# A change to a kernel

A Trainium2 kernel in raw Bass. Each change is traced through the code before it is run; then its result is given, and at the end why.

## The inputs

From the reference program:

~~~python
kernel_name = 'mk_decoder_postln_d1_seqx_r8_0eec67'
~~~

The reference program's inputs, by name, type and shape:

~~~text
x: float32 [1, 1024, 128]
ctx_1024: float32 [1, 6404, 128]
mask_Bx1xSxS2_fk0: float32 [1, 1, 1024, 6404]
L0_attn_wq: float32 [128, 128]
L0_attn_bq: float32 [128]
L0_attn_wk: float32 [128, 128]
L0_attn_bk: float32 [128]
L0_attn_wv: float32 [128, 128]
L0_attn_bv: float32 [128]
L0_attn_wo: float32 [128, 128]
L0_attn_bo: float32 [128]
L0_xattn_Wq: float32 [128, 128]
L0_xattn_bq: float32 [128]
L0_xattn_Wk: float32 [128, 128]
L0_xattn_bk: float32 [128]
L0_xattn_Wv: float32 [128, 128]
L0_xattn_bv: float32 [128]
L0_xattn_Wo: float32 [128, 128]
L0_xattn_bo: float32 [128]
L0_ffn_Wg: float32 [128, 8]
L0_ffn_W1: float32 [8, 128, 176]
L0_ffn_W2: float32 [8, 128, 176]
L0_ffn_W3: float32 [8, 176, 128]
L0_ffn_Ws1: float32 [128, 352]
L0_ffn_Ws2: float32 [128, 352]
L0_ffn_Ws3: float32 [352, 128]
~~~

## The kernel

This version passes the check below. Parts that the changes do not touch are left out, as marked.

~~~python
from contextlib import ExitStack
import numpy as np
import concourse.bass as bass
from concourse import mybir
F32 = mybir.dt.float32
BF16 = mybir.dt.bfloat16
I32 = mybir.dt.int32
ALU = mybir.AluOpType
ACT = mybir.ActivationFunctionType
AX = mybir.AxisListType
P = 128
BANK = 512
T = 1024
D = 128
H = 16
HD = D // H
PAIRS = H // 2
QT = T // P
HALVES = T // BANK
LC = 6404
NC_ = -(-LC // P)
LP = NC_ * P
CH = [(c, min(BANK, LP - c)) for c in range(0, LP, BANK)]
E, HE, HS = 8, 176, 352
HID = E * HE + HS
FCH = [(c, min(P, HID - c)) for c in range(0, HID, P)]
FORDER = [j for j, (c, _) in enumerate(FCH) if c >= E * HE] + [j for j, (c, _) in enumerate(FCH) if c < E * HE]
NEXP = sum(c < E * HE for c, _ in FCH)
SCALE = float(1.0 / np.sqrt(np.float32(HD)))
MASKED = -1.0e9
EPS = 1e-5
SPREAD = 60.0
VW = HD + 1
# ... lines 34 to 39 left out
RING = 6
class Plan:
    def __init__(self, name, tiles, slots, causal):
        self.name, self.tiles, self.slots, self.causal = name, tiles, slots, causal
# ... lines 44 to 47 left out
        self.ring = RING if self.n % RING == 0 else 4
        assert self.n % slots == 0 and self.n % self.ring == 0
        self.groups = [(a, list(range(k, min(k + 2, tiles)))) for a in range(2) for k in range(0, tiles, 2)]
        self.per_head = len(self.groups) // 2
    def group_of(self, s):
        a, kt = self.steps[s]
        return a * self.per_head + kt // 2
    def last_step(self, g):
        a, kts = self.groups[g]
# ... lines 57 to 61 left out
SELF = Plan("self", T // P, 2, True)
CROSS = Plan("cross", NC_, 3, False)
def build(nc, A, out):
    ctx = ExitStack()
    with ctx:
        def sb(name, shape, dt=F32):
            return ctx.enter_context(nc.sbuf_tensor(name, shape, dt))
        def dram(name, shape, dt):
            return nc.dram_tensor(name, shape, dt)
        sems = {}
        def sem(name):
            if name not in sems:
                sems[name] = ctx.enter_context(nc.semaphore(name))
            return sems[name]
        class Chain:
            def __init__(self, eng, name):
                self.eng, self.sem, self.n = eng, sem(name), 0
            def link(self, ins):
                self.n += 1
                ins.then_inc(self.sem, 1)
                self.eng.wait_ge(self.sem, self.n)
        ps = ctx.enter_context(nc.psum_tensor("ps", [P, 8, BANK], F32))
        flat = ps[:, :, :].rearrange("p b n -> p (b n)")
        region_k = sb("region_k", [P, LP])
        region_m = sb("region_m", [P, LP])
        ctxT = region_k
        kT_cross = region_m
        kst = {"cross": region_k[:, :].bitcast(BF16), "self": sb("kst_self", [P, 2 * T], BF16)[:, :]}
        qs = sb("qs", [P, H, T], BF16)
        ring = sb("ring", [P, RING, T])
        vx = {"self": sb("vx_self", [P, H, SELF.tiles, VW]), "cross": sb("vx_cross", [P, H, CROSS.tiles, VW])}
        vh = [sb(f"vh{a}", [P, NC_, VW]) for a in range(2)]
        oev = [sb(f"oev{a}", [P, HALVES, BANK]) for a in range(2)]
        PIECE = LP // PAIRS
        spare = ring[:, 4:6, :].rearrange("p s n -> p (s n)")
        kp_tmp = spare[:, 0:PIECE]
        kp = spare[:, PIECE:PIECE + 3 * PIECE // 2].bitcast(BF16).rearrange("p (i n) -> p i n", i=3)
        qp = sb("qp", [P, 3, T], BF16)
        kp_self = spare[:, 0:3 * T // 2].bitcast(BF16).rearrange("p (i n) -> p i n", i=3)
        qT = {"self": sb("qT_self", [P, T]), "cross": sb("qT_cross", [P, T])}
        kT_self = sb("kT_self", [P, T])
        xT = sb("xT", [P, T])
        xn = sb("xn", [P, QT, D])
        yn = sb("yn", [P, QT, D])
        w = {n: sb("w_" + n, [P, D]) for n in ("q1", "k1", "v1", "o1", "q2", "k2", "v2", "o2")}
        bcol = {n: sb("b_" + n, [P, 1]) for n in ("q1", "k1", "q2", "k2")}
        brow = {n: sb("b_" + n, [P, D]) for n in ("v1", "o1", "v2", "o2")}
        ident = sb("ident", [P, P])
        identb = sb("identb", [P, P], BF16)
        trib = sb("trib", [P, P], BF16)
        hblk = sb("hblk", [P, H])
        ext = {n: sb("ext_" + n, [P, 2]) for n in ("self", "cross")}
# ... lines 114 to 120 stand in the diff
        st = sb("st", [P, QT, 6])
        mv = sb("mv", [P, QT, 2])
        rstd = sb("rstd", [P, QT])
        wg = sb("wg", [P, E])
        tri8 = sb("tri8", [P, E, E])
        lg = sb("lg", [P, QT, E])
        mx8 = sb("mx8", [P, QT])
# ... lines 128 to 139 stand in the diff
            n = pl.name
            scored, exped, valued = sem(n + "_scored"), sem(n + "_exped"), sem(n + "_valued")
            evicted, vh_ready, k_loaded = sem(n + "_evicted"), sem(n + "_vh_ready"), sem(n + "_k_loaded")
            def scores(p, first, s):
                a, kt = pl.steps[s]
                slot = s % pl.slots
                if not (first and s < pl.slots):
# ... lines 147 to 149 left out
                keys = kst[n][:, bass.ds((p % 2) * pl.width + kt * P, P)]
                for x in pl.halves(kt):
                    q0 = pl.first_query(kt, x)
                    queries = lambda lo, hi: qs[:, bass.ds(2 * p + a, 1), lo:hi].rearrange("p h n -> p (h n)")
                    at = 2 * slot * BANK
                    if pl.causal and q0 == kt * P:
                        pe.matmul(flat[:, at + q0:at + q0 + P], identb[:, :], trib[:, :], start=True, stop=False)
                        last = pe.matmul(flat[:, at + q0:at + q0 + P], keys, queries(q0, q0 + P), start=False, stop=True)
                        q0 += P
                    if q0 < (x + 1) * BANK:
                        last = pe.matmul(flat[:, at + q0:at + (x + 1) * BANK], keys, queries(q0, (x + 1) * BANK),
                                         start=True, stop=True)
                last.then_inc(scored, 1)
            def values(p, first, gi):
                a, kts = pl.groups[gi]
# ... lines 165 to 189 left out
            for gi in range(len(pl.groups)):
                if pl.last_step(gi) + pl.lag >= pl.n:
                    values(PAIRS - 1, False, gi)
        def exponentials(act, pl):
            n = pl.name
            scored, exped, valued = sem(n + "_scored"), sem(n + "_exped"), sem(n + "_valued")
            def pair(p, first):
                for s in range(pl.n):
                    a, kt = pl.steps[s]
                    slot, q0 = s % pl.slots, pl.first_query(kt, pl.halves(kt)[0])
                    before = s - pl.ring
                    if before >= 0:
                        act.wait_ge(valued, g(p, len(pl.groups), pl.group_of(before) + 1))
                    elif not first:
                        act.wait_ge(valued, g(p - 1, len(pl.groups), pl.group_of(before + pl.n) + 1))
                    act.wait_ge(scored, g(p, pl.n, s + 1))
                    act.activation(ring[:, s % pl.ring, q0:], flat[:, 2 * slot * BANK + q0:2 * (slot + 1) * BANK],
                                   ACT.Exp).then_inc(exped, 1)
            pair(0, True)
            with act.Fori(1, PAIRS) as p:
                pair(p, False)
        def evict(dve, pl, p, first, a):
            n = pl.name
            dve.wait_ge(sem(n + "_valued"), g(p, len(pl.groups), (a + 1) * pl.per_head))
            if not first:
                dve.wait_ge(sem(f"{n}_stored{a}"), g(p, 64, 0))
            for x in range(HALVES):
                dve.tensor_copy(oev[a][:, x, :], ps[:, 6 + x, :]).then_inc(sem(n + "_evicted"), 1)
        def head_values(pool, pl, then=lambda p: None):
            n = pl.name
            def pair(p, first):
                for a in range(2):
                    if not first:
                        pool.wait_ge(sem(n + "_valued"), g(p - 1, len(pl.groups), (a + 1) * pl.per_head))
                    pool.tensor_copy(vh[a][:, 0:pl.tiles, :],
                                     vx[n][:, bass.ds(2 * p + a, 1), :, :].rearrange("p h t c -> p (h t) c"))\
                        .then_inc(sem(n + "_vh_ready"), 1)
                then(p)
            pair(0, True)
            with pool.Fori(1, PAIRS) as p:
                pair(p, False)
        def load_keys(sp, pl, p):
            n = pl.name
            for a in range(2):
                row = STACK * a
                for part in range(3):
                    terms = [i for i in range(NTERM) if KPART[i] == part]
                    src = kscr[n][bass.ds(2 * p + a, 1), part]
                    src = bass.AP(src.tensor, src.offset, [[0, len(terms)], [pl.width, HD], [1, pl.width]])
                    sp.dma_start(kst[n][row:row + HD * len(terms), bass.ds((p % 2) * pl.width, pl.width)], src)\
                        .then_inc(sem(n + "_k_loaded"), 16)
                    row += HD * len(terms)
        def store_heads(sp, pl):
            n = pl.name
            def pair(p, first, last):
                if not last:
                    if not first:
                        sp.wait_ge(sem(n + "_scored"), g(p, pl.n, 0))
# ... lines 248 to 261 left out
            for a in range(2):
                sp.wait_ge(sem(f"{n}_stored{a}"), g(PAIRS, 64, 0))
            for part in range(2):
                skip = P if pl.causal and part else 0
                for i, (row, step) in enumerate(((0, T), (HD, 0))):
                    src = bass.AP(oscr[n], (part * H * VW + row) * T + skip, [[VW * T, H], [step, HD], [1, T - skip]])
                    sp.dma_start(ring[:, 2 * i + part, skip:], src).then_inc(sem(n + "_gathered"), 16)
# ... lines 269 to 273 left out
        def queries_pe(pe, n, wq):
            for x in range(HALVES):
                last = pe.matmul(ps[:, x, :], wq[:, :], xT[:, x * BANK:(x + 1) * BANK], start=True, stop=True)
            last.then_inc(sem(n + "_q_projected"), 1)
# ... lines 278 to 284 left out
        def queries_dve(dve, ch, n, bq):
            dve.wait_ge(sem(n + "_q_projected"), 1)
            ch.link(dve.tensor_scalar(qT[n][:, :], flat[:, 0:T], bq[:, :], SCALE, ALU.add, ALU.mult))
            split(dve, ch, qT[n][:, :], [qp[:, i, :] for i in range(3)], ring[:, 1, :]).then_inc(sem(n + "_q_split"), 1)
        def bounds_dve(dve, ch, n):
# ... lines 290 to 296 left out
            dve.tensor_tensor(ring[:, 2, :], ring[:, 0, :], ring[:, 2, :], ALU.subtract).then_inc(sem(n + "_bound_terms"), 2)
            dve.wait_ge(sem(n + "_bounds"), 1)
            dve.tensor_scalar(shift[:, :], flat[0:H, 0:T], -1.0, None, ALU.mult).then_inc(sem(n + "_shift"), 1)
            dve.wait_ge(sem(n + "_bounds"), 2)
            ch.link(dve.tensor_scalar(inr[:, :], flat[0:H, 2 * BANK:2 * BANK + T], SPREAD, None, ALU.is_le))
            dve.tensor_reduce(good[0:H, GOOD[n]:GOOD[n] + 1], inr[:, :], AX.X, ALU.add).then_inc(sem(n + "_ranged"), 1)
        def queries_sp(sp, n):
            sp.wait_ge(sem(n + "_q_split"), 1)
            for part in range(3):
                src = bass.AP(qscr[n], part * HD * T, [[3 * HD * T, H], [T, HD], [1, T]])
# ... lines 307 to 310 left out
            for a in range(2):
                row, t = STACK * a, 0
                while t < NTERM:
# ... lines 314 to 316 left out
                    src = qscr[n][a:H:2, 0:m].rearrange("h r d n -> h (r d) n").rearrange("h r n -> r h n")
                    sp.dma_start(qs[row:row + m * HD, a:H:2, :], src).then_inc(sem(n + "_q_loaded"), 16)
                    row, t = row + m * HD, t + m
            sp.wait_ge(sem(n + "_shift"), 1)
            sp.dma_start(sscr[n][:, :], shift[:, :]).then_inc(sem(n + "_shift_stored"), 16)
            sp.wait_ge(sem(n + "_shift_stored"), 16)
            for a in range(2):
                row = STACK * a + SHIFT_ROW
# ... lines 325 to 341 stand in the diff
            dve.wait_ge(sem(n + "_y"), 1)
            ch.link(dve.tensor_tensor(yn[:, :, :].rearrange("p t c -> p (t c)"), flat[:, 0:T],
                                      xn[:, :, :].rearrange("p t c -> p (t c)"), ALU.add))
            for t in range(QT):
                last = dve.bn_stats(st[:, t, :], yn[:, t, :])
            ch.link(last)
            for t in range(QT):
                last = dve.bn_aggr(mv[:, t, :], st[:, t, :])
            ch.link(last)
            dve.tensor_scalar(rstd[:, :], mv[:, :, 1], EPS, None, ALU.add).then_inc(sem(n + "_var"), 1)
            dve.wait_ge(sem(n + "_std"), 1)
            ch.link(dve.reciprocal(rstd[:, :], rstd[:, :]))
            for t in range(QT):
                dve.tensor_scalar(dst[:, t, :], yn[:, t, :], mv[:, t, 0:1], rstd[:, t:t + 1], ALU.subtract, ALU.mult)\
                    .then_inc(sem(n + "_normed"), 1)
        def norm_act(act, n):
            act.wait_ge(sem(n + "_var"), 1)
            act.activation(rstd[:, :], rstd[:, :], ACT.Sqrt).then_inc(sem(n + "_std"), 1)
        def turn_pe(pe, n, src):
            for t in range(QT):
                pe.wait_ge(sem(n + "_normed"), t + 1)
                last = pe.transpose(ps[:, 2 + t // 4, t % 4 * P:(t % 4 + 1) * P], src[:, t, :], ident[:, :])
            last.then_inc(sem(n + "_turned"), 1)
# ... lines 365 to 375 stand in the diff
            for part in range(3):
                sp.dma_start(bass.AP(kscr["self"], part * HD * T, [[3 * HD * T, H], [T, HD], [1, T]]), kp_self[:, part, :])\
                    .then_inc(sem("self_k_stored"), 16)
            sp.wait_ge(sem("self_k_stored"), 48)
            sp.wait_ge(sem("stacks_cleared"), 3)
            for a in range(2):
                for b in range(2):
                    row = STACK * a + SHIFT_ROW
                    sp.dma_start(kst["self"][row:row + 1, b * T:(b + 1) * T], A["c_ones"][:, 0:T]).then_inc(sem("kfix_self"), 16)
            load_keys(sp, SELF, 0)
            queries_sp(sp, "self")
        def hbuf(i):
            return ring[:, i % 4, 0:BANK]
        @block.sync
        def _(sp):
            ld = lambda dst, src, s: sp.dma_start(dst, src).then_inc(sem(s), 16)
            ld(xT[:, :], A["xT"], "ld_xT")
            for n in ("q1", "k1", "v1"):
                ld(w[n][:, :], A["w_" + n], "ld_" + n)
            for n in ("q1", "k1"):
                ld(bcol[n][:, :], A["b_" + n], "ld_bcol")
            ld(brow["v1"][:, :], bass.AP(A["b_v1"].tensor, 0, [[0, P], [1, D]]), "ld_brow1")
            for i, n in enumerate(("hblk", "trib", "identb", "ident")):
                ld({"hblk": hblk, "trib": trib, "identb": identb, "ident": ident}[n][:, :], A["c_" + n], "ld_const")
            for n in ("k2", "v2"):
                ld(w[n][:, :], A["w_" + n], "ld_kv2")
            ld(bcol["k2"][:, :], A["b_k2"], "ld_kv2")
            ld(brow["v2"][:, :], bass.AP(A["b_v2"].tensor, 0, [[0, P], [1, D]]), "ld_kv2")
            queries_sp_self(sp)
            store_heads(sp, SELF)
# ... lines 406 to 411 left out
            for b in range(2):
                for a in range(2):
                    row = STACK * a + SHIFT_ROW
                    sp.dma_start(kst["cross"][row:row + 1, b * LP:(b + 1) * LP], A["c_ones"]).then_inc(sem("kfix_cross"), 16)
                    sp.dma_start(kst["cross"][row + 1:row + 4, b * LP:(b + 1) * LP], mscr[:, :]).then_inc(sem("kfix_cross"), 16)
# ... lines 417 to 422 stand in the diff
            for j, (c, m) in enumerate(FCH[:NEXP]):
                r = 0
# ... lines 425 to 431 stand in the diff
            sp.wait_ge(sem("stored"), 16)
# ... lines 433 to 440 stand in the diff
                ld(w[n][:, :], A["w_" + n], "ld_late")
            ld(bcol["q2"][:, :], A["b_q2"], "ld_late")
            for n in ("o1", "o2"):
                ld(brow[n][:, :], bass.AP(A["b_" + n].tensor, 0, [[0, P], [1, D]]), "ld_late")
            ld(wg[:, :], A["wg"], "ld_late")
            ld(tri8[:, :, :], bass.AP(A["c_tri8"].tensor, 0, [[0, P], [E, E], [1, E]]), "ld_late")
            pool.memset(kst["self"], 0.0).then_inc(sem("stacks_cleared"), 1)
            pool.memset(qs[:, :, :], 0.0).then_inc(sem("q_zeroed"), 1)
            pool.wait_ge(sem("q_zeroed"), 1)
            for a in range(2):
                r = STACK * a + 32
                pool.memset(qs[r:r + 32, a:H:2, :], 1.0).then_inc(sem("stacks_cleared"), 1)
                pool.wait_ge(sem("stacks_cleared"), a + 2)
            for i, n in enumerate(("self", "cross")):
# ... lines 455 to 460 stand in the diff
                    pool.dma_start(bass.AP(kscr["cross"], p * PIECE + part * HD * LP, [[3 * HD * LP, H], [LP, HD], [1, PIECE]]),
                                   kp[:, part, :]).then_inc(sem("k_stored"), 16)
            head_values(pool, SELF, store_key_piece)
            pool.wait_ge(sem("ctx_projected"), len(CH) * 2)
# ... lines 465 to 475 stand in the diff
            pe.wait_ge(sem("ld_q1"), 16)
            queries_pe(pe, "self", w["q1"])
            pe.wait_ge(sem("ld_k1"), 16)
            for x in range(HALVES):
                last = pe.matmul(ps[:, 2 + x, :], w["k1"][:, :], xT[:, x * BANK:(x + 1) * BANK], start=True, stop=True)
            last.then_inc(sem("self_k_projected"), 1)
            pe.wait_ge(sem("ld_v1"), 16)
            for t in range(QT):
                last = pe.matmul(ps[:, 4 + t // 4, t % 4 * P:(t % 4 + 1) * P], xT[:, t * P:(t + 1) * P], w["v1"][:, :],
                                 start=True, stop=True)
            last.then_inc(sem("self_v_projected"), 1)
            pe.wait_ge(sem("ld_kv2"), 64)
            pe.wait_ge(sem("self_v_ready"), 1)
            for i, (c, m) in enumerate(CH):
# ... lines 490 to 496 stand in the diff
                if i:
                    pe.wait_ge(sem("cross_v_ready"), i)
                for t in range(m // P):
                    last = pe.matmul(ps[:, 5, t * P:(t + 1) * P], ctxT[:, c + t * P:c + (t + 1) * P], w["v2"][:, :],
                                     start=True, stop=True)
                last.then_inc(sem("ctx_projected"), 1)
            pe.wait_ge(sem("sums_cleared"), 1)
            pe.wait_ge(sem("self_q_loaded"), 16 * QLOADS)
            pe.wait_ge(sem("kfix_self"), 64)
# ... lines 506 to 512 stand in the diff
            bounds_pe(pe, "cross")
            pe.wait_ge(sem("cross_q_loaded"), 16 * QLOADS)
# ... lines 515 to 521 stand in the diff
                last = pe.matmul(ps[:, 4, t * E:(t + 1) * E], xT[:, t * P:(t + 1) * P], wg[:, :], start=True, stop=True)
            last.then_inc(sem("routed"), 1)
            pe.wait_ge(sem("ld_ffn"), 48)
            def hidden(i):
                j, x = UNITS[i]
                c, m = FCH[j]
# ... lines 528 to 531 left out
                for k, wk in enumerate((w1, w2)):
                    last = pe.matmul(ps[0:m, 2 * (i % 3) + k, :], wk[:, c:c + m], xT[:, x * BANK:(x + 1) * BANK],
                                     start=True, stop=True)
                last.then_inc(sem("hidden"), 1)
            def down(i):
                j, x = UNITS[i]
                c, m = FCH[j]
                if j >= NEXP:
                    pe.wait_ge(sem("gated"), i + 1)
                else:
                    pe.wait_ge(sem("activated"), i + 1 - 2 * (len(FCH) - NEXP))
                pe.matmul(ps[:, 6 + x, :], w3[0:m, j, :], hbuf(i)[0:m, :], start=j == FORDER[0],
# ... lines 544 to 547 left out
            for t in range(QT):
                last = pe.transpose(ps[0:E, 4 + t // 4, t % 4 * P:(t % 4 + 1) * P], sel[:, t, :], ident[:, :])
# ... lines 550 to 555 left out
            for t in range(QT):
                last = pe.transpose(ps[:, t // 4, t % 4 * P:(t % 4 + 1) * P], ring[:, 5, t * P:(t + 1) * P], ident[:, :])
            last.then_inc(sem("ffn_y"), 1)
        @block.scalar
        def _(act):
# ... lines 561 to 566 stand in the diff
            for i, (j, x) in enumerate(UNITS):
                m = FCH[j][1]
                act.wait_ge(sem("hidden"), i + 1)
                if i >= 4:
                    act.wait_ge(sem("down"), i - 3)
                act.activation(hbuf(i)[0:m, :], ps[0:m, 2 * (i % 3), :], ACT.Silu).then_inc(sem("silued"), 1)
            norm_act(act, "ffn")
        @block.vector
        def _(dve):
            ch = Chain(dve, "dve_chain")
            ch.link(dve.memset(good[:, :], 0.0))
            dve.memset(ps[:, 6:8, :], 0.0).then_inc(sem("sums_cleared"), 1)
            dve.wait_ge(sem("ld_bcol"), 32)
            queries_dve(dve, ch, "self", bcol["q1"])
            dve.wait_ge(sem("self_k_projected"), 1)
            ch.link(dve.tensor_scalar(kT_self[:, :], flat[:, 2 * BANK:2 * BANK + T], bcol["k1"][:, :], None, ALU.add))
            split(dve, ch, kT_self[:, :], [kp_self[:, i, :] for i in range(3)], ring[:, 1, :]).then_inc(sem("self_k_split"), 1)
# ... lines 584 to 586 left out
            for t in range(QT):
                last = dve.tensor_tensor(vx["self"][:, :, t, 0:HD],
# ... lines 589 to 595 left out
            for i, (c, m) in enumerate(CH):
                dve.wait_ge(sem("ctx_projected"), 2 * i + 1)
                dve.tensor_scalar(kT_cross[:, c:c + m], ps[:, 4, 0:m], bcol["k2"][:, :], None, ALU.add).then_inc(sem("k_evicted"), 1)
# ... lines 599 to 601 left out
                    last = dve.tensor_tensor(vx["cross"][:, :, 4 * i + t, 0:HD],
                                             ps[:, 5, t * P:(t + 1) * P].rearrange("p (h d) -> p h d", d=HD),
                                             brow["v2"][:, :].rearrange("p (h d) -> p h d", d=HD), ALU.add)
                last.then_inc(sem("cross_v_ready"), 1)
            dve.wait_ge(sem("ld_mk"), 16)
            ch.link(dve.tensor_scalar(mku[:, :], mk[:, :], MASKED, None, ALU.mult))
            split(dve, ch, mku[:, :], [mkp[:, i, :] for i in range(3)], mku[:, :]).then_inc(sem("mask_split"), 1)
            W = LP // 8
            dve.wait_ge(sem("k_evicted"), len(CH))
            for p in range(PAIRS):
# ... lines 612 to 622 left out
                n = min(W, LC - c)
                dve.tensor_reduce(extc[:, 0, p:p + 1], kT_cross[:, c:c + n], AX.X, ALU.max).then_inc(sem("extrema"), 1)
                dve.tensor_reduce(extc[:, 1, p:p + 1], kT_cross[:, c:c + n], AX.X, ALU.min).then_inc(sem("extrema"), 1)
                evict(dve, SELF, p, p == 0, 1)
            dve.wait_ge(sem("extrema"), 2 * PAIRS)
            ch.link(dve.tensor_reduce(ext["cross"][:, 0:1], extc[:, 0, :], AX.X, ALU.max))
            ch.link(dve.tensor_reduce(ext["cross"][:, 1:2], extc[:, 1, :], AX.X, ALU.min))
            dve.wait_ge(sem("ld_x"), 16)
            dve.wait_ge(sem("ld_late"), 16 * 8)
            for t in range(QT):
                last = dve.tensor_tensor(xn[:, t, :], xn[:, t, :], brow["o1"][:, :], ALU.add)
            ch.link(last)
            dve.wait_ge(sem("self_valued"), g(PAIRS, len(SELF.groups), 0))
            dve.memset(ring[:, 1, 0:P], 0.0)
            ch.link(dve.memset(ring[:, 3, 0:P], 0.0))
            normalise_heads(dve, ch, "self")
            norm_dve(dve, ch, "self", xn)
            turn_dve(dve, "self")
            queries_dve(dve, ch, "cross", bcol["q2"])
            bounds_dve(dve, ch, "cross")
# ... lines 643 to 654 stand in the diff
            ch.link(dve.tensor_copy(lg[:, :, :].rearrange("p t e -> p (t e)"), ps[:, 4, 0:QT * E]))
            lj = bass.AP(lg, 0, [[QT * E, P], [E, QT], [0, E], [1, E]])
            le = bass.AP(lg, 0, [[QT * E, P], [E, QT], [1, E], [0, E]])
            low = bass.AP(tri8, 0, [[E * E, P], [0, QT], [E, E], [1, E]])
            ch.link(dve.tensor_tensor(rk[0], lj, le, ALU.is_ge))
            ch.link(dve.tensor_tensor(rk[0], rk[0], low, ALU.mult))
            ch.link(dve.tensor_tensor(rk[1], lj, le, ALU.is_gt))
            ch.link(dve.tensor_tensor(rk[0], rk[0], rk[1], ALU.max))
            ch.link(dve.tensor_reduce(sel[:, :, :], rk[0], AX.X, ALU.add))
            ch.link(dve.tensor_reduce(mx8[:, :], lg[:, :, :], AX.X, ALU.max))
            ch.link(dve.tensor_scalar(sel[:, :, :], sel[:, :, :], 2.0, None, ALU.is_lt))
            dve.tensor_tensor(lg[:, :, :], lg[:, :, :], bass.AP(mx8, 0, [[QT, P], [1, QT], [0, E]]), ALU.subtract)\
                .then_inc(sem("logits_shifted"), 1)
            dve.wait_ge(sem("logits_exped"), 1)
            ch.link(dve.tensor_tensor(sel[:, :, :], sel[:, :, :], lg[:, :, :], ALU.mult))
            ch.link(dve.tensor_reduce(mx8[:, :], sel[:, :, :], AX.X, ALU.add))
            ch.link(dve.reciprocal(mx8[:, :], mx8[:, :]))
            dve.tensor_tensor(sel[:, :, :], sel[:, :, :], bass.AP(mx8, 0, [[QT, P], [1, QT], [0, E]]), ALU.mult)\
                .then_inc(sem("sel_ready"), 1)
            dve.wait_ge(sem("wT_turned"), 1)
            dve.tensor_copy(wT[:, :], flat[0:E, 4 * BANK:4 * BANK + T]).then_inc(sem("wT_ready"), 1)
            for i, (j, x) in enumerate(UNITS):
                m = FCH[j][1]
                h = hbuf(i)[0:m, :]
                dve.wait_ge(sem("silued"), i + 1)
# ... lines 680 to 690 stand in the diff
            norm_dve(dve, ch, "ffn", yn)
def kernel(**inputs):
    import numpy as _np
    import ml_dtypes as _ml
    import concourse.bacc as _bacc
    from concourse import mybir as _mybir
    from concourse.bass_utils import run_bass_kernel_spmd as _run
    i = {k: _np.asarray(v) for k, v in inputs.items()}
    bf = _ml.bfloat16
    f = _np.float32
    ctx = _np.zeros((LP, D), f)
    ctx[:LC] = i["ctx_1024"][0]
    mask = _np.ones((T, LP), f)
    mask[:, :LC] = i["mask_Bx1xSxS2_fk0"][0, 0]
    cat = lambda a, s: _np.concatenate([_np.transpose(i[a], (1, 0, 2)).reshape(D, E * HE), i[s]], 1)
    w3 = _np.zeros((len(FCH) * P, D), f)
    w3[:HID] = _np.concatenate([i["L0_ffn_W3"].reshape(E * HE, D), i["L0_ffn_Ws3"]], 0)
    arrays = {
        "x": i["x"], "xT": i["x"][0].T, "ctxT": ctx.T, "mask": mask,
        "w_q1": i["L0_attn_wq"], "w_k1": i["L0_attn_wk"], "w_v1": i["L0_attn_wv"], "w_o1": i["L0_attn_wo"],
        "w_q2": i["L0_xattn_Wq"].T, "w_k2": i["L0_xattn_Wk"].T, "w_v2": i["L0_xattn_Wv"].T, "w_o2": i["L0_xattn_Wo"].T,
        "b_q1": i["L0_attn_bq"][:, None], "b_k1": i["L0_attn_bk"][:, None],
        "b_q2": i["L0_xattn_bq"][:, None], "b_k2": i["L0_xattn_bk"][:, None],
        "b_v1": i["L0_attn_bv"][None], "b_o1": i["L0_attn_bo"][None],
        "b_v2": i["L0_xattn_bv"][None], "b_o2": i["L0_xattn_bo"][None],
        "wg": i["L0_ffn_Wg"], "w1": cat("L0_ffn_W1", "L0_ffn_Ws1"), "w2": cat("L0_ffn_W2", "L0_ffn_Ws2"),
        "w3": w3.reshape(len(FCH), P, D).transpose(1, 0, 2),
# ... lines 718 to 723 stand in the diff
    sent, args = {}, {}
    for name, a in arrays.items():
        a = _np.ascontiguousarray(a)
        sent[f"in_{name}"] = a
        args[name] = nc.dram_tensor(f"in_{name}", a.shape, _mybir.dt.from_np(a.dtype), kind="ExternalInput").ap()
    out = nc.dram_tensor("out_0", (1, T, D), _mybir.dt.float32, kind="ExternalOutput").ap()
# ... lines 730 to 733 left out
~~~

## The check

Each version is built for the chip and then run in the instruction-level simulator with its race detector on. The run must end, and the outputs must be finite and agree with the reference within bounds. A version can fail by a data race, a semaphore race, a deadlock, NaN or inf, wrong values, a read of memory that it has not written, or a refusal by the build. The simulator fills memory that was never written with NaN and refuses most reads of bytes that still belong to an earlier tile. The race detector takes semaphore waits and drains, with what follows from them, as order. Queue order serves between TensorE's matmuls and transposes, except in the row-tile case below; on another engine it does not order a compute instruction's write after an earlier compute instruction's read, whatever the distance. It also counts as data races, when nothing orders them, two engines on one PSUM bank and 32-partition quadrant, reads included; two matmuls from different row tiles of one tiling mode into one bank and quadrant; and two Pool instructions in which different Q7 cores both read or both write the same 16 partitions, the cores being counted from each operand's start partition. A wait on an engine's compute instruction covers its earlier compute instructions. Most reads of SBUF or PSUM bytes last written under another tensor's name are refused, padding included.

## Change 1, to the kernel above

~~~diff
--- before.py
+++ after.py
@@ -114,7 +114,7 @@
         extc = sb("extc", [P, 2, 8])
         shift = sb("shift", [H, T], BF16)
         inr = sb("inr", [H, T])
-        good = sb("good", [P, 48])
+        good = sb("good", [P, 72])
         mk = sb("mk", [P, NC_])
         mku = sb("mku", [P, NC_])
         mkp = sb("mkp", [P, 3, NC_], BF16)
@@ -128,12 +128,23 @@
         rk = [spare[:, i * QT * E * E:(i + 1) * QT * E * E].rearrange("p (t e j) -> p t e j", e=E, j=E) for i in range(2)]
         sel = sb("sel", [P, QT, E])
         wT = sb("wT", [E, T])
+        ones = sb("ones", [P, 1])
+        goods = sb("goods", [P, 2])
+        held = sb("held", [1, 4])
+        flag = sb("flag", [1, 1], I32)
+        stat = sb("stat", [P, 4])
+        MW = -(-LC // 8)
+        MPIECES = [(c, min(MW, LC - c)) for c in range(0, LC, MW)]
+        MCOLS = len(MPIECES)
+        mchk = [kst["self"].bitcast(F32), yn[:, :, :].rearrange("p t c -> p (t c)")]
+        row0 = region_m[:, 0:LC]
         qscr = {n: dram("qscr_" + n, [H, 3, HD, T], BF16) for n in ("self", "cross")}
         kscr = {"self": dram("kscr_self", [H, 3, HD, T], BF16), "cross": dram("kscr_cross", [H, 3, HD, LP], BF16)}
         sscr = {n: dram("sscr_" + n, [H, T], BF16) for n in ("self", "cross")}
         mscr = dram("mscr", [3, LP], BF16)
         oscr = {n: dram("oscr_" + n, [2, H, VW, T], F32) for n in ("self", "cross")}
         wscr = dram("wscr", [E, T], F32)
+        kTscr = dram("kTscr", [P, LP], F32)
         block = ctx.enter_context(nc.Block())
         g = lambda pair, per, off: pair * per + off
         def scores_and_values(pe, pl):
@@ -325,17 +336,19 @@
                 sp.dma_start(qs[row:row + 1, a:H:2, :], bass.AP(sscr[n], a * T, [[0, 1], [2 * T, PAIRS], [1, T]]))\
                     .then_inc(sem(n + "_q_loaded"), 16)
         QLOADS = 2 * 3 + 2
-        GOOD = {"self": 0, "cross": 1}
+        LOADED = 4
+        GOOD = {"self": 0, "cross": 1, "mask_sign": 2, "mask_rows": 4}
+        HOLD = 2 * H * T + T * LC + LP
         def normalise_heads(dve, ch, n):
             dve.wait_ge(sem(n + "_gathered"), 64)
             ch.link(dve.tensor_tensor(ring[:, 2, :], ring[:, 2, :], ring[:, 3, :], ALU.add))
             ch.link(dve.reciprocal(ring[:, 2, :], ring[:, 2, :]))
             ch.link(dve.tensor_tensor(ring[:, 0, :], ring[:, 0, :], ring[:, 1, :], ALU.add))
             dve.tensor_tensor(ring[:, 0, :], ring[:, 0, :], ring[:, 2, :], ALU.mult).then_inc(sem(n + "_heads"), 1)
-        def project_out(pe, n, wo):
+        def project_out(pe, n, wo, heads):
             pe.wait_ge(sem(n + "_heads"), 1)
             for t in range(QT):
-                last = pe.matmul(ps[:, t // 4, t % 4 * P:(t % 4 + 1) * P], ring[:, 0, t * P:(t + 1) * P], wo[:, :],
+                last = pe.matmul(ps[:, t // 4, t % 4 * P:(t % 4 + 1) * P], heads[:, t * P:(t + 1) * P], wo[:, :],
                                  start=True, stop=True)
             last.then_inc(sem(n + "_y"), 1)
         def norm_dve(dve, ch, n, dst):
@@ -365,11 +378,108 @@
         def turn_dve(dve, n):
             dve.wait_ge(sem(n + "_turned"), 1)
             dve.tensor_copy(xT[:, :], flat[:, 2 * BANK:2 * BANK + T]).then_inc(sem(n + "_xT"), 1)
+        srow = qs[:, :, :].rearrange("p h n -> p (h n)").bitcast(F32)
+        mrow = [ring[:, :, :].rearrange("p s n -> p (s n)"), oev[0][:, :, :].rearrange("p x n -> p (x n)")]
+        MR = RING * T
+        heads_g = oev[1][:, :, :].rearrange("p x n -> p (x n)")
+        probT = xT[:, :].rearrange("p (b n) -> p b n", b=2)
+        qhead, orow = w["q1"], w["k1"]
+        keys_of = {"gself": T, "gcross": LC}
+        def key_chunks(n):
+            return [(c, min(BANK, keys_of[n] - c)) for c in range(0, keys_of[n], BANK)]
+        def key_groups(pl):
+            return [list(range(k, min(k + 4, pl.tiles))) for k in range(0, pl.tiles, 4)]
+        def general_pe(pe, n, pl, kT, q):
+            chunks, groups = key_chunks(n), key_groups(pl)
+            with pe.Fori(0, QT) as qt:
+                with pe.Fori(0, H) as h:
+                    it = qt * H + h
+                    pe.wait_ge(sem(n + "_qhead"), it + 1)
+                    for c, (k0, m) in enumerate(chunks):
+                        if c >= 4:
+                            pe.wait_ge(sem(n + "_masked"), it * len(chunks) + c - 3)
+                        pe.matmul(ps[:, c % 4, 0:m], qhead[:, :], kT[:, k0:k0 + m], start=True, stop=True)\
+                            .then_inc(sem(n + "_scored"), 1)
+                    pe.wait_ge(sem(n + "_exped"), it + 1)
+                    def turn(i):
+                        if i >= 2:
+                            pe.wait_ge(sem(n + "_probT"), it * len(groups) + i - 1)
+                        for j, kt in enumerate(groups[i]):
+                            last = pe.transpose(ps[:, 4 + i % 2, j * P:(j + 1) * P], srow[:, kt * P:(kt + 1) * P], ident[:, :])
+                        last.then_inc(sem(n + "_turned_p"), 1)
+                    turn(0)
+                    for i, kts in enumerate(groups):
+                        if i + 1 < len(groups):
+                            turn(i + 1)
+                        pe.wait_ge(sem(n + "_probT"), it * len(groups) + i + 1)
+                        for j, kt in enumerate(kts):
+                            last = pe.matmul(ps[:, 6, 0:HD], probT[:, i % 2, j * P:(j + 1) * P],
+                                             vx[pl.name][:, bass.ds(h, 1), kt, 0:HD].rearrange("p h d -> p (h d)"),
+                                             start=kt == 0, stop=kt == pl.tiles - 1)
+                        last.then_inc(sem(n + "_summed"), 1)
+                pe.wait_ge(sem(n + "_headed"), (qt + 1) * H)
+                pe.transpose(ps[:, 7, 0:P], orow[:, :], ident[:, :]).then_inc(sem(n + "_turned_o"), 1)
+        def general_act(act, n, pl):
+            groups = key_groups(pl)
+            with act.Fori(0, QT) as qt:
+                with act.Fori(0, H) as h:
+                    it = qt * H + h
+                    act.wait_ge(sem(n + "_maxed"), it + 1)
+                    act.activation(srow[:, 0:keys_of[n]], srow[:, 0:keys_of[n]], ACT.Exp, bias=stat[:, 1:2],
+                                   accum_out=stat[:, 2:3]).then_inc(sem(n + "_exped"), 1)
+                    for i, kts in enumerate(groups):
+                        act.wait_ge(sem(n + "_turned_p"), it * len(groups) + i + 1)
+                        if i >= 2:
+                            act.wait_ge(sem(n + "_summed"), it * len(groups) + i - 1)
+                        act.activation(probT[:, i % 2, 0:len(kts) * P], ps[:, 4 + i % 2, 0:len(kts) * P], ACT.Copy)\
+                            .then_inc(sem(n + "_probT"), 1)
+        def general_dve(dve, n, pl, q, factor):
+            chunks, groups = key_chunks(n), key_groups(pl)
+            with dve.Fori(0, QT) as qt:
+                with dve.Fori(0, H) as h:
+                    it = qt * H + h
+                    dve.tensor_scalar(qhead[:, :], q[:, bass.ds(qt * P, P)], hblk[:, bass.ds(h, 1)], None, ALU.mult)\
+                        .then_inc(sem(n + "_qhead"), 1)
+                    dve.wait_ge(sem(n + "_mask_in"), (qt + 1) * 32)
+                    for c, (k0, m) in enumerate(chunks):
+                        mask = mrow[0][:, k0:k0 + m] if k0 < MR else mrow[1][:, k0 - MR:k0 - MR + m]
+                        dve.wait_ge(sem(n + "_scored"), it * len(chunks) + c + 1)
+                        dve.scalar_tensor_tensor(out=srow[:, k0:k0 + m], in0=mask, scalar=factor, in1=ps[:, c % 4, 0:m],
+                                                 op0=ALU.mult, op1=ALU.add).then_inc(sem(n + "_masked"), 1)
+                    dve.wait_ge(sem(n + "_masked"), (it + 1) * len(chunks))
+                    dve.tensor_reduce(stat[:, 0:1], srow[:, 0:keys_of[n]], AX.X, ALU.max).then_inc(sem(n + "_max"), 1)
+                    dve.wait_ge(sem(n + "_max"), it + 1)
+                    dve.tensor_scalar(stat[:, 1:2], stat[:, 0:1], -1.0, None, ALU.mult).then_inc(sem(n + "_maxed"), 1)
+                    dve.wait_ge(sem(n + "_exped"), it + 1)
+                    dve.reciprocal(stat[:, 3:4], stat[:, 2:3]).then_inc(sem(n + "_inverse"), 1)
+                    dve.wait_ge(sem(n + "_inverse"), it + 1)
+                    dve.wait_ge(sem(n + "_summed"), (it + 1) * len(groups))
+                    dve.tensor_scalar(orow[:, bass.ds(h * HD, HD)], ps[:, 6, 0:HD], stat[:, 3:4], None, ALU.mult)\
+                        .then_inc(sem(n + "_headed"), 1)
+                dve.wait_ge(sem(n + "_turned_o"), qt + 1)
+                dve.tensor_copy(heads_g[:, bass.ds(qt * P, P)], ps[:, 7, 0:P]).then_inc(sem(n + "_heads_copied"), 1)
+            dve.wait_ge(sem(n + "_heads_copied"), QT)
+        def general_sp(sp, n, mask):
+            wide = keys_of[n]
+            cut = MR if wide > MR else wide // 2
+            def load(qt):
+                rows = mask[bass.ds(qt * P, P), :]
+                second = mrow[1][:, 0:wide - cut] if wide > MR else mrow[0][:, cut:wide]
+                sp.dma_start(mrow[0][:, 0:cut], rows[:, 0:cut]).then_inc(sem(n + "_mask_in"), 16)
+                sp.dma_start(second, rows[:, cut:wide]).then_inc(sem(n + "_mask_in"), 16)
+            load(0)
+            with sp.Fori(1, QT) as qt:
+                sp.wait_ge(sem(n + "_masked"), qt * H * len(key_chunks(n)))
+                load(qt)
+        def fast_failed(eng):
+            eng.wait_ge(sem("flagged"), 1)
+            return eng.value_load(flag[0:1, 0:1], min_val=0, max_val=1) != 0
         w1 = region_m[:, 0:HID]
         w2 = region_m[:, HID:2 * HID]
         w3 = region_m[:, 2 * HID:2 * HID + len(FCH) * D].rearrange("p (j c) -> p j c", c=D)
         wbc = [qs[:, :, :].rearrange("p h n -> p (h n)").bitcast(F32)[:, i * T:(i + 1) * T] for i in range(8)] + \
             [region_k[:, i * T:(i + 1) * T] for i in range(3)]
+        WSEGS = sum((c + m - 1) // HE - c // HE + 1 for c, m in FCH[:NEXP])
         UNITS = [(j, x) for j in FORDER for x in range(HALVES)]
         def queries_sp_self(sp):
             sp.wait_ge(sem("self_k_split"), 1)
@@ -417,6 +527,14 @@
             load_keys(sp, CROSS, 0)
             queries_sp(sp, "cross")
             store_heads(sp, CROSS)
+            with sp.If(fast_failed(sp)):
+                sp.dma_start(region_k[:, :], kTscr[:, :]).then_inc(sem("general_in"), 16)
+                sp.dma_start(xn[:, :, :], A["x"][0].rearrange("(t p) c -> p t c", p=P)).then_inc(sem("general_in"), 16)
+                general_sp(sp, "gself", A["c_causal"])
+                sp.wait_ge(sem("gself_masked"), QT * H * len(key_chunks("gself")))
+                general_sp(sp, "gcross", A["mask"])
+            with sp.Else():
+                sp.nop()
             sp.wait_ge(sem("wT_ready"), 1)
             sp.dma_start(wscr[:, :], wT[:, :]).then_inc(sem("w_stored"), 16)
             sp.wait_ge(sem("w_stored"), 16)
@@ -425,7 +543,7 @@
                 while r < m:
                     e = (c + r) // HE
                     k = min(m - r, (e + 1) * HE - c - r)
-                    sp.dma_start(wbc[j][r:r + k, :], bass.AP(wscr, e * T, [[0, k], [1, T]])).then_inc(sem(f"w_spread{j}"), 16)
+                    sp.dma_start(wbc[j][r:r + k, :], bass.AP(wscr, e * T, [[0, k], [1, T]])).then_inc(sem("w_spread"), 16)
                     r += k
             sp.wait_ge(sem("ffn_normed"), QT)
             sp.dma_start(out[0].rearrange("(t p) c -> p t c", p=P), yn[:, :, :]).then_inc(sem("stored"), 16)
@@ -433,8 +551,9 @@
         @block.gpsimd
         def _(pool):
             ld = lambda dst, src, s: pool.dma_start(dst, src).then_inc(sem(s), 16)
-            for i, (c, m) in enumerate(CH):
-                ld(ctxT[:, c:c + m], A["ctxT"][:, c:c + m], f"ld_ctx{i}")
+            for i in range(0, len(CH), LOADED):
+                c, m = CH[i][0], sum(m for _, m in CH[i:i + LOADED])
+                ld(ctxT[:, c:c + m], A["ctxT"][:, c:c + m], f"ld_ctx{i // LOADED}")
             ld(mk[:, :], A["mask"][0, :].rearrange("(p j) -> p j", p=P), "ld_mk")
             ld(xn[:, :, :], A["x"][0].rearrange("(t p) c -> p t c", p=P), "ld_x")
             for n in ("o1", "q2", "o2"):
@@ -455,6 +574,8 @@
                 pool.memset(vx[n][:, :, :, HD:VW], 1.0).then_inc(sem("v_ones"), 1)
                 pool.wait_ge(sem("v_ones"), i + 1)
             pool.wait_ge(sem("self_v_ready"), 1)
+            pool.wait_ge(sem("k_evicted"), len(CH))
+            pool.dma_start(kTscr[:, :], kT_cross[:, :]).then_inc(sem("kT_saved"), 16)
             def store_key_piece(p):
                 pool.wait_ge(sem("k_split"), g(p, 1, 1))
                 for part in range(3):
@@ -465,11 +586,20 @@
             pool.memset(region_k[:, :], 0.0).then_inc(sem("cross_cleared"), 1)
             pool.wait_ge(sem("k_stored"), PAIRS * 48)
             pool.wait_ge(sem("extrema"), 2 * PAIRS)
+            pool.wait_ge(sem("kT_saved"), 16)
+            ld(row0, bass.AP(A["mask"].tensor, 0, [[0, P], [1, LC]]), "ld_row0")
+            pool.wait_ge(sem("cross_v_ready"), len(CH))
+            pool.wait_ge(sem("self_valued"), g(PAIRS, len(SELF.groups), 0))
+            def load_mask_rows(p):
+                for j, (c, m) in enumerate(MPIECES):
+                    if j >= 2:
+                        pool.wait_ge(sem("checked"), g(p, MCOLS, j - 1))
+                    pool.dma_start(mchk[j % 2][:, 0:m], A["mask"][bass.ds(p * P, P), c:c + m])\
+                        .then_inc(sem(f"ld_mask{j % 2}"), 16)
+            head_values(pool, CROSS, load_mask_rows)
+            pool.wait_ge(sem("checked"), MCOLS * PAIRS)
             for dst, src in ((w1, "w1"), (w2, "w2"), (w3, "w3")):
                 ld(dst, A[src], "ld_ffn")
-            pool.wait_ge(sem("cross_v_ready"), len(CH))
-            pool.wait_ge(sem("self_valued"), g(PAIRS, len(SELF.groups), 0))
-            head_values(pool, CROSS)
         @block.tensor
         def _(pe):
             pe.wait_ge(sem("ld_xT"), 16)
@@ -490,7 +620,7 @@
                 if i == 1:
                     pe.wait_ge(sem("ld_const"), 64)
                     bounds_pe(pe, "self")
-                pe.wait_ge(sem(f"ld_ctx{i}"), 16)
+                pe.wait_ge(sem(f"ld_ctx{i // LOADED}"), 16)
                 if i:
                     pe.wait_ge(sem("k_evicted"), i)
                 pe.matmul(ps[:, 4, 0:m], w["k2"][:, :], ctxT[:, c:c + m], start=True, stop=True).then_inc(sem("ctx_projected"), 1)
@@ -506,7 +636,7 @@
             pe.wait_ge(sem("self_ranged"), 1)
             scores_and_values(pe, SELF)
             pe.wait_ge(sem("ld_late"), 16 * 8)
-            project_out(pe, "self", w["o1"])
+            project_out(pe, "self", w["o1"], ring[:, 0, :])
             turn_pe(pe, "self", xn)
             pe.wait_ge(sem("self_xT"), 1)
             queries_pe(pe, "cross", w["q2"])
@@ -515,7 +645,19 @@
             pe.wait_ge(sem("kfix_cross"), 128)
             pe.wait_ge(sem("cross_ranged"), 1)
             scores_and_values(pe, CROSS)
-            project_out(pe, "cross", w["o2"])
+            pe.wait_ge(sem("goods_summed"), 2)
+            pe.matmul(ps[0:1, 0, 0:2], ones[:, :], goods[:, :], start=True, stop=True).then_inc(sem("goods_counted"), 1)
+            with pe.If(fast_failed(pe)):
+                general_pe(pe, "gself", SELF, kT_self[:, :], qT["self"])
+                project_out(pe, "gself", w["o1"], heads_g)
+                turn_pe(pe, "gself", xn)
+                pe.wait_ge(sem("gself_xT"), 1)
+                queries_pe(pe, "gcross", w["q2"])
+                general_pe(pe, "gcross", CROSS, region_k[:, :], qT["cross"])
+                pe.wait_ge(sem("general_done"), 1)
+            with pe.Else():
+                pe.nop()
+            project_out(pe, "cross", w["o2"], ring[:, 0, :])
             turn_pe(pe, "cross", xn)
             pe.wait_ge(sem("cross_xT"), 1)
             for t in range(QT):
@@ -561,6 +703,12 @@
             exponentials(act, SELF)
             norm_act(act, "self")
             exponentials(act, CROSS)
+            with act.If(fast_failed(act)):
+                general_act(act, "gself", SELF)
+                norm_act(act, "gself")
+                general_act(act, "gcross", CROSS)
+            with act.Else():
+                act.nop()
             norm_act(act, "cross")
             act.wait_ge(sem("logits_shifted"), 1)
             act.activation(lg[:, :, :], lg[:, :, :], ACT.Exp).then_inc(sem("logits_exped"), 1)
@@ -643,12 +791,57 @@
             for t in range(QT):
                 last = dve.tensor_tensor(xn[:, t, :], xn[:, t, :], brow["o2"][:, :], ALU.add)
             ch.link(last)
-            evict(dve, CROSS, 0, True, 0)
-            evict(dve, CROSS, 0, True, 1)
+            ch.link(dve.memset(ones[:, :], 1.0))
+            ch.link(dve.tensor_scalar(mku[:, :], mk[:, :], 0.0, None, ALU.is_ge))
+            ch.link(dve.tensor_reduce(good[:, GOOD["mask_sign"]:GOOD["mask_sign"] + 1], mku[:, :], AX.X, ALU.add))
+            ch.link(dve.tensor_scalar(mku[:, :], mk[:, :], 0.0, None, ALU.is_equal))
+            dve.tensor_reduce(goods[:, 1:2], mku[:, :], AX.X, ALU.add).then_inc(sem("goods_summed"), 1)
+            dve.wait_ge(sem("ld_row0"), 16)
+            def check_mask(p, j):
+                c, m = MPIECES[j]
+                piece = mchk[j % 2][:, 0:m]
+                dve.wait_ge(sem(f"ld_mask{j % 2}"), g(p, 8 * MCOLS, 16 * (j // 2 + 1)))
+                dve.tensor_tensor(piece, piece, row0[:, c:c + m], ALU.is_equal).then_inc(sem("compared"), 1)
+                dve.wait_ge(sem("compared"), g(p, MCOLS, j + 1))
+                dve.tensor_reduce(good[:, bass.ds(p * MCOLS + GOOD["mask_rows"] + j, 1)], piece, AX.X, ALU.add)\
+                    .then_inc(sem("checked"), 1)
+            def cross_pair(p, first):
+                for a in range(2):
+                    for j in range(a * MCOLS // 2, (a + 1) * MCOLS // 2):
+                        check_mask(p, j)
+                    evict(dve, CROSS, p, first, a)
+            cross_pair(0, True)
             with dve.Fori(1, PAIRS) as p:
-                evict(dve, CROSS, p, False, 0)
-                evict(dve, CROSS, p, False, 1)
+                cross_pair(p, False)
+            dve.wait_ge(sem("checked"), MCOLS * PAIRS)
+            dve.tensor_reduce(goods[:, 0:1], good[:, :], AX.X, ALU.add).then_inc(sem("goods_summed"), 1)
+            dve.wait_ge(sem("goods_counted"), 1)
+            ch.link(dve.tensor_scalar(held[:, 0:1], ps[0:1, 0, 0:1], float(HOLD), None, ALU.not_equal))
+            ch.link(dve.tensor_scalar(held[:, 1:2], ps[0:1, 0, 1:2], 0.5, None, ALU.is_lt))
+            dve.tensor_tensor(flag[:, :], held[:, 0:1], held[:, 1:2], ALU.max).then_inc(sem("flagged"), 1)
             normalise_heads(dve, ch, "cross")
+            with dve.If(fast_failed(dve)):
+                gch = Chain(dve, "dve_general_chain")
+                dve.wait_ge(sem("general_in"), 32)
+                dve.wait_ge(sem("cross_heads"), 1)
+                general_dve(dve, "gself", SELF, qT["self"], -float(np.finfo(np.float32).max))
+                for t in range(QT):
+                    last = dve.tensor_tensor(xn[:, t, :], xn[:, t, :], brow["o1"][:, :], ALU.add)
+                last.then_inc(sem("gself_heads"), 1)
+                dve.wait_ge(sem("gself_heads"), 1)
+                norm_dve(dve, gch, "gself", xn)
+                turn_dve(dve, "gself")
+                dve.wait_ge(sem("gcross_q_projected"), 1)
+                gch.link(dve.tensor_scalar(qT["cross"][:, :], flat[:, 0:T], bcol["q2"][:, :], SCALE, ALU.add, ALU.mult))
+                for t in range(QT):
+                    last = dve.tensor_tensor(xn[:, t, :], xn[:, t, :], brow["o2"][:, :], ALU.add)
+                gch.link(last)
+                gch.link(dve.memset(srow[:, LC:LP], 0.0))
+                general_dve(dve, "gcross", CROSS, qT["cross"], MASKED)
+                dve.tensor_copy(ring[:, 0, :], heads_g).then_inc(sem("general_done"), 1)
+                dve.wait_ge(sem("general_done"), 1)
+            with dve.Else():
+                dve.nop()
             norm_dve(dve, ch, "cross", xn)
             turn_dve(dve, "cross")
             dve.wait_ge(sem("routed"), 1)
@@ -680,11 +873,9 @@
                 if j >= NEXP:
                     dve.tensor_tensor(h, ps[0:m, 2 * (i % 3) + 1, :], h, ALU.mult).then_inc(sem("gated"), 1)
                 else:
-                    c = FCH[j][0]
-                    segs = (c + m - 1) // HE - c // HE + 1
                     dve.tensor_tensor(h, ps[0:m, 2 * (i % 3) + 1, :], h, ALU.mult).then_inc(sem("gated"), 1)
                     dve.wait_ge(sem("gated"), i + 1)
-                    dve.wait_ge(sem(f"w_spread{j}"), 16 * segs)
+                    dve.wait_ge(sem("w_spread"), 16 * WSEGS)
                     dve.tensor_tensor(h, h, wbc[j][0:m, x * BANK:(x + 1) * BANK], ALU.mult).then_inc(sem("activated"), 1)
             dve.wait_ge(sem("down"), len(UNITS))
             dve.tensor_copy(ring[:, 5, :], flat[:, 6 * BANK:8 * BANK]).then_inc(sem("yT_copied"), 1)
@@ -718,6 +909,7 @@
         "c_ones": _np.ones((1, LP), bf), "c_ident": _np.eye(P, dtype=f), "c_identb": _np.eye(P).astype(bf),
         "c_trib": _np.where(_np.arange(P)[None, :] < _np.arange(P)[:, None], -1e30, 0.0).astype(bf),
         "c_hblk": (_np.arange(P)[:, None] // HD == _np.arange(H)[None, :]).astype(f),
+        "c_causal": (_np.arange(T)[None, :] > _np.arange(T)[:, None]).astype(f),
         "c_tri8": (_np.arange(E)[None, :] < _np.arange(E)[:, None]).astype(f),
     }
     nc = _bacc.Bacc("TRN2", target_bir_lowering=False, num_devices=1)
~~~

### Trace

1. Hunks in order.
- `good` grows 48 to 72 columns.
- New `ones`, `goods`, `held`, `flag`, `stat`; views `mchk` over `kst["self"]` and `yn`, `row0` over `region_m`; DRAM `kTscr`.
- `project_out` takes `heads`; constants `LOADED`, `HOLD` are added, and `GOOD` is extended.
- General routines for PE, ACT, DVE and SP use `srow` (qs), `mrow` (ring, oev[0]), `heads_g` (oev[1]), banks 0 to 7 and `gself_*`/`gcross_*` semaphores.
- SP gets an If on `flag`, and `w_spread{j}` becomes one `w_spread`.
- Pool: ctx loads are grouped by four, `kT_cross` is saved, `row0` is loaded, mask rows stream through `mchk` in `load_mask_rows`, and FFN weights load after `checked`.
- PE: `ld_ctx{i // LOADED}`, a count matmul in bank 0, and an If. ACT: an If.
- DVE: mask checks between cross evictions, the flag, and an If. The host adds `c_causal`.

2. Space. LC=6404 gives NC_=51 and LP=6528. In bytes per partition: regions 52224, kst_self 4096, qs 32768, ring 24576, vx 33984, vh 3672, oev 8192, qp 6144, qT 8192, kT_self 4096, xT 4096, xn and yn 8192, w 4096, bcol 16, brow 2048, ident/identb/trib/hblk 1088, ext and extc 80, shift and inr 6144, good/mk/mku/mkp 906, st through sel 1120, wT 4096. The sum is 209826, and the new tensors and columns add 144, giving 209970. The Trainium skill gives about 208 KiB usable per partition, 212992 bytes, so small rounding per tensor still fits.

3. Shapes. MW = 801, so there are eight pieces, the last being 6404-5607=797 wide. `mchk[0]` is 2048 bf16 = 1024 fp32 and `yn` is 8*128=1024, so both hold 801. Columns of `good` reach 7*8+4+7=67, below 72. That is in bounds.

4. Does `HOLD` match the count? The two range columns give 16384 each, the mask sign count is 128*51=6528, and the rows give 1024*6404. The total is 6596992, under 2^24, so fp32 counts it exactly.

5. Saving the keys. `pool.wait_ge(sem("k_evicted"), len(CH))` precedes the read of `kT_cross`, and PE and DVE need nothing further from Pool in the printed ctx loop, `v_ones` having been set already. The `row0` load overwrites `region_m` only after `extrema` 16 and `kT_saved` 16. This closes.

6. `ld_ctx`: 13 chunks form groups of 4, 4, 4 and 1, the last starting at i=12. Each index has one DMA and one full wait at 16. Good.

7. The first trip of `load_mask_rows(0)` into `mchk[0]`: `kst["self"]` is last read by the self score matmuls. Pool waits `self_valued` at `g(PAIRS, ...)`, which comes after every self score. The byte reuse is closed by that line.

8. The first trip into `mchk[1]`, which is `yn`: with j=1 the guard `if j >= 2` is false, so `pool.dma_start(mchk[j % 2][:, 0:m], ...)` issues with no wait of its own. What has Pool waited for? `k_stored`, `extrema` 16, `kT_saved`, `cross_v_ready` 13 and `self_valued` full. In `head_values(pool, CROSS, ...)`, `pair(0, True)` skips its `_valued` wait.

9. Who touches `yn` then? DVE calls `norm_dve(dve, ch, "self", xn)`. It waits `self_y`, writes `yn` by `ch.link(dve.tensor_tensor(yn...` and reads it in `bn_stats` and in the eight final `tensor_scalar` instructions. `self_y` follows `project_out` on PE, which needs `self_heads`, which needs `self_gathered` 64. All of that lies after `self_valued` reached its full value. Pool waits for none of `self_y`, `self_normed`, `self_turned` or any cross semaphore before j=1.

10. Could DVE hold the DMA back or wait for it first? Its first wait on `ld_mask1` is in `check_mask`, after the self norm and the cross query work. So neither side is ordered against the other: a DMA writes 801 columns of `yn` while DVE may write or read the same bytes. This is a data race in the fast path, whatever `flag` turns out to be. If the mask lands first, the norm overwrites it and the comparison would fail; if it lands during the norm, `xn` is damaged.

11. The turn from pair 0 to pair 1. DMA j=7 waits for `checked` 6, so checks 0 to 5 are done. Pair 1 then waits `cross_valued` for both heads of pair 0 and issues j=0 and j=1 without a `checked` wait. DVE does checks 4 to 7 after evicting head 0 and before evicting head 1. The end of PE's head 1 sums can need head 0's eviction, but no printed line ties it to checks 6 and 7. Lines 165 to 189 are left out, yet `evict(..., 1)` of the pair itself waits for `valued`, so `valued` cannot wait for that eviction. DMA j=0 of pair 1 can thus overwrite `mchk[0]` under check 6. Two DMAs on `ld_mask0` may also be in flight around the wait for 64; the Trainium skill warns that a shared count may then be filled by the later one. This comes later than step 9.

12. The `ld_mask` totals: four DMAs per buffer and pair give 64, matching `8 * MCOLS`. Waits of 16, 32, 48 and 64 fit. Arithmetic is fine; the order is not.

13. The count matmul writes bank 0 after the cross values and `goods_summed` 2. DVE reads it after `goods_counted`, and `project_out` rewrites bank 0 only after `cross_heads`, incremented after those linked reads. This closes.

14. The general branch: SP's `load(0)` writes `ring[:, 0, :]` after `flagged`, while DVE still runs `normalise_heads(dve, ch, "cross")` on that slot. SP has no wait on `cross_heads`. This is another race, but only if `flag` is nonzero.

15. `w_spread`: all users wait for the full `16 * WSEGS`, so no partial count is used. FFN weights wait for `checked` 64 before overwriting `row0`.

16. Weighing: the unordered DMA into `yn` against the self normalisation is met first and exists on every schedule, since nothing orders the pair. The pair-boundary overwrite and semaphore sharing follow. The forecast is a data race.

Verdict before the run: it fails with a data race (chance of passing: 4 in 100).

### Result

The version failed with a data race.

~~~text
RaceCondition: Single-core race (core 0)
WRITE(yn) without proper synchronization with prior op WRITE(yn) that updates ld_mask1 to 16, but this WRITE only waited on ld_mask1 >= 0. The prior op is SDMA packets on SWDGE queue 0 (qPoolDynamic) engines 0,1,2,3,4,5,6,7,8,9,10,11,12,13,14,15 (#41 on engine 0).
Prior Instruction I-893 :  PL DMACopy out=[dt.float32@yn_set:[[1024, 128], [1, 801]]] in=[dt.float32@in_mask_set+801:[[6528, 128], [1, 801]]] queue=qPoolDynamic mode=Copy oob_is_err=True cce_op=AluOpType.bypass single_packet=False ant_dge_precooked=False  update:S[ld_mask1]+=16
Current Instruction I-11764 : DVE TensorTensor wait:S[self_y]>=1 out=[dt.float32@yn_set:[[1024, 128], [1, 1024]]] in=[dt.float32@ps_set:[[4096, 128], [1, 1024]], dt.float32@xn_set:[[1024, 128], [1, 1024]]] op=AluOpType.add  update:S[dve_chain]++1
~~~

## Trying a fix

Steps 8 to 10 found this: I-893, the j=1 mask load into `yn`, against I-11764, the self norm's add. Pool must wait for `self_normed` at `QT`. Steps 11 and 14 name sibling faults: pair-end `checked` and SP's missing `cross_heads`; both are mended.

~~~diff
--- before.py
+++ after.py
@@ -529,4 +529,5 @@
             store_heads(sp, CROSS)
             with sp.If(fast_failed(sp)):
+                sp.wait_ge(sem("cross_heads"), 1)
                 sp.dma_start(region_k[:, :], kTscr[:, :]).then_inc(sem("general_in"), 16)
                 sp.dma_start(xn[:, :, :], A["x"][0].rearrange("(t p) c -> p t c", p=P)).then_inc(sem("general_in"), 16)
@@ -591,4 +592,5 @@
             pool.wait_ge(sem("cross_v_ready"), len(CH))
             pool.wait_ge(sem("self_valued"), g(PAIRS, len(SELF.groups), 0))
+            pool.wait_ge(sem("self_normed"), QT)
             def load_mask_rows(p):
                 for j, (c, m) in enumerate(MPIECES):
@@ -597,4 +599,5 @@
                     pool.dma_start(mchk[j % 2][:, 0:m], A["mask"][bass.ds(p * P, P), c:c + m])\
                         .then_inc(sem(f"ld_mask{j % 2}"), 16)
+                pool.wait_ge(sem("checked"), g(p, MCOLS, MCOLS))
             head_values(pool, CROSS, load_mask_rows)
             pool.wait_ge(sem("checked"), MCOLS * PAIRS)
~~~

The eighth `self_normed` increment follows every self-norm access to `yn`, and that norm needs nothing Pool issues later. The pair-end wait lets one load per buffer fly; checks 4 to 7 need only head 0's eviction, so no cycle appears. `cross_heads` comes before DVE's If. Space is unchanged. The remaining risk is a fault in the left-out lines or the flag reads that the first race hid; it seems moderate. Chance of passing: 77 in 100.

The patched version passed the check.

The run confirms that the reported race is gone; the patched version was not run on a chip. The `self_normed` wait cures it, keeping the mask checks. It also holds back the j=0 load and first cross `vh` copies. The pair-end wait asks for check 7 before the next pair's `vh` copies and j=0 load. Neither it nor `cross_heads` was tested alone. "need only head 0's eviction" is false: checks 4 to 7 also need their mask loads.

## Why change 1 failed

A borrowed buffer needs its last earlier use ordered before its first borrowed use, here by a wait. Before the change only DVE computed in `yn`, under chained waits, and SP's final store waited for `ffn_normed`.

A chip would be exposed too, by the code. A load landing during the normalisation can damage `xn`. A load overwritten by it leaves piece 1 unequal to `row0`, so the count misses `HOLD`. No chip run is shown.

The trace in hindsight. The forecast was right. Steps 8 to 10 decided it.

Step 9 has one false phrase, Pool waits for none of "any cross semaphore before j=1". It waits for `cross_v_ready` at 13, as step 8 lists, and that does not order the normalisation.

Step 11's overwrite and shared count at the pair boundary hold on the printed lines, with lines 165 to 189 unseen. In the patched version the pair-end wait on `checked` at 8p+8 closes both. Step 14's race is closed by SP's wait for `cross_heads` before `load(0)`. That race needs a nonzero `flag`, and no run is shown to have taken that branch. The failing run settles only the pair in its message, and the passing run does not test the other two hunks singly.

To carry over. When a change streams DMA data into a buffer borrowed from another phase, check that the issuing queue waits, directly or through what another wait implies, for that phase's last access before the first loads, which a reuse guard such as `if j >= 2` skips, and check the same loads again at each outer-loop boundary.
